# A change to a kernel

A Trainium2 kernel in raw Bass. Each change is traced through the code before it is run; then its result is given, and at the end why.

## The inputs

From the reference program:

~~~python
kernel_name = 'mk_audio_tower_d1_tok_audfeat512_r4_ed8c6d'
~~~

The reference program's inputs, by name, type and shape:

~~~text
x: float32 [64, 375, 128]
L0_tok_W_in: float32 [4, 128, 128]
L0_tok_b_in: float32 [4, 128]
L0_tok_W_out: float32 [4, 128, 128]
L0_tok_b_out: float32 [4, 128]
L0_tok_core_diag: float32 [5, 128]
L0_attn_Q: float32 [8, 128, 128]
L0_attn_V: float32 [8, 128, 16]
L0_ffn_gate_w: float32 [8, 128]
L0_ffn_w1: float32 [8, 512, 128]
L0_ffn_w2: float32 [8, 128, 512]
L0_ffn_w3: float32 [8, 512, 128]
L0_ffn_sw1: float32 [512, 128]
L0_ffn_sw2: float32 [128, 512]
~~~

## The kernel

This version passes the check below. Parts that the changes do not touch are left out, as marked.

~~~python
from contextlib import ExitStack
import concourse.bass as bass
from concourse import mybir
F32 = mybir.dt.float32
BF16 = mybir.dt.bfloat16
I32 = mybir.dt.int32
U32 = mybir.dt.uint32
ALU = mybir.AluOpType
ACT = mybir.ActivationFunctionType
AX = mybir.AxisListType
D = 128
BATCH = 64
# ... lines 13 to 22 stand in the diff
HD = 16
VW = 32
E = 8
INNER = 512
NC = INNER // 128
TOKENS = BATCH * TOK
# ... lines 29 to 31 left out
IDW = D + 4
# ... lines 33 to 39 left out
SHARED_UP = ((PAIRS, 0), (PAIRS, 4), (PAIRS, 6), (PAIRS, 8), (PAIRS, 11), (PAIRS + 1, 2))
SHARED_DOWN = ((PAIRS, 4), (PAIRS, 7), (PAIRS, 9), (PAIRS + 1, 1), (PAIRS + 1, 5))
# ... lines 42 to 49 stand in the diff
        eng.wait_ge(sem, count)
def wait_apart(eng, sem, count, met):
# ... lines 52 to 54 left out
    wait(eng, sem, count)
def iterations(eng, step):
    for it in range(-2, FIRST_FULL):
# ... lines 58 to 62 left out
    for it in range(FIRST_FULL + 2 * turns, PAIRS + 2):
        step(it, it % 2)
def tiles(eng, step, ready=None):
# ... lines 66 to 69 left out
    with eng.Fori(1, TILES // LISTED - 1) as turn:
        for n in range(LISTED):
            step(turn * LISTED + n, n, turn)
    for t in range((TILES // LISTED - 1) * LISTED, TILES):
# ... lines 74 to 79 stand in the diff
    ctx = ExitStack()
    with ctx:
        def sb(name, shape, dt=F32):
            return ctx.enter_context(nc.sbuf_tensor(name, shape, dt))
        def sem(name):
            return ctx.enter_context(nc.semaphore(name))
# ... lines 86 to 92 left out
        q_sb = sb("q_sb", [128, HEADS, D])
        v_sb = sb("v_sb", [128, HEADS * HD])
        gate_sb = sb("gate_sb", [128, E])
        wide = sb("wide", [128, 2 * E * INNER])
        up_w = [sb(f"up_w{i}", [128, 2, INNER]) for i in range(SLOTS)]
        w2_sb = sb("w2_sb", [128, E * INNER])
        sw1_sb = sb("sw1_sb", [128, INNER])
        sw2_sb = sb("sw2_sb", [128, INNER])
        ident = sb("ident", [128, 128])
        before = sb("before", [128, 128], BF16)
# ... lines 103 to 109 stand in the diff
        x_sq = sb("x_sq", [128, 2, FRAMES])
        xl = [sb(f"xl{i}", [128, 2, FRAMES]) for i in range(LAYERS)]
# ... lines 112 to 118 stand in the diff
        mv1 = sb("mv1", [128, RT, 2])
# ... lines 120 to 138 stand in the diff
        h2 = [r[:, :, IDW:IDW + D] for r in rows]
        pad_row = sb("pad_row", [128, IDW])
        st2 = sb("st2", [128, RT, 6])
# ... lines 142 to 148 stand in the diff
        top_f = sb("top_f", [128, RT])
# ... lines 150 to 177 left out
        z_flat = [z[i][:, :, :].rearrange("p a n -> p (a n)") for i in range(LAYERS + 1)]
        got = [z_flat[i][:, 0:IDW] for i in range(BANKED)]
        xgT = [xn[:, i, :] for i in range(2)]
# ... lines 181 to 190 stand in the diff
        pT0_ps, pT1_ps, pv_ps, d_ps = bank
        mix_ps, b_ps = side_ps[:, 0:512], side_ps[:, 512:1024]
        up_ps = (pT0_ps, pT1_ps, score_ps[:, 0:512], score_ps[:, 512:1024])
        y_ps = (d_ps, b_ps)
# ... lines 195 to 201 stand in the diff
            return a * 16 + u - (1 if isinstance(a, int) and a < 2 and u > 0 else 0)
        def last_pair(c):
            return isinstance(c, int) and c == PAIRS - 1
# ... lines 205 to 218 stand in the diff
            "gp_const", "dve_const", "core_ready",
            "xin_loaded", "x_squared", "mix_mm", "mix_act", "z0_act", "squared", "z_added", "pooled_ok",
            "hT_tr", "h_out", "stat1", "mean1", "var1_eps", "rstd1_ok", "xn_ok", "xn_tr", "xnT_ok",
            "qx_mm", "qx_ok", "xv_mm", "xv_ok", "h_kept",
            "score_mm", "max_ok", "exp_ok", "pT_tr", "pTA_ok", "pTB_ok", "pv_mm", "oT_ok", "oT_tr",
            "rden_ok", "attn_ok", "h2_ok", "stat2", "mean2", "var2_eps", "rstd2_ok", "xn2_ok",
            "xn2_tr", "xn2T_ok", "gate_mm", "logits_ok", "top_ok", "topi_ok", "topf_ok",
            "istop_ok", "chosen_ok", "rank_mm", "place_ok", "placeof_ok", "placef_ok", "placei_ok",
            "next_ok", "ids_stepped", "ids_ok", "pad_ok", "padded",
            "table_step", "table_ok",
            "h2_stored", "xn2T_stored", "up_weights", "sh_mm", "gelu_ok", "ysh_mm", "base_ok", "w1_ok", "w3_ok",
            "up_mm", "x_tr", "xgT_ok", "tanh_ok", "gate_ok", "hid_ok",
            "tile_ids_ok", "down_mm", "res_ok")}
        xs_in = [sem(f"xs_in{i}") for i in range(XS)]
        base_in = [sem(f"base_in{i}") for i in range(BASES)]
        scattered = [sem(f"scattered{i}") for i in range(2)]
        base_stored = [sem(f"base_stored{i}") for i in range(BASES)]
        got_in = [sem(f"got_in{i}") for i in range(BANKED)]
        stored = [sem(f"stored{i}") for i in range(RES)]
        block = ctx.enter_context(nc.Block())
        @block.sync
        def _(sp):
            sp.dma_start(w_in_sb[:, :, :], w_in).then_inc(s["mixer_weights"], 16)
            sp.dma_start(xin[:, :, :], xT[:, 0:2 * FRAMES].rearrange("p (a n) -> p a n", a=2)).then_inc(s["xin_loaded"], 16)
            sp.dma_start(q_sb[:, :, :], q_w).then_inc(s["attn_weights"], 16)
            sp.dma_start(v_sb[:, :], v_w).then_inc(s["attn_weights"], 16)
            sp.dma_start(gate_sb[:, :], gate_w).then_inc(s["attn_weights"], 16)
            sp.dma_start(w2_sb[:, :], w2).then_inc(s["expert_weights"], 16)
            sp.dma_start(sw1_sb[:, :], sw1).then_inc(s["shared_weights"], 16)
            sp.dma_start(sw2_sb[:, :], sw2).then_inc(s["shared_weights"], 16)
            sp.wait_ge(s["filled"], 1)
            sp.dma_start(sorted_rows[E * CAP:E * CAP + 128, :], pad_row[:, :]).then_inc(s["dummy_rows"], 16)
# ... lines 251 to 268 stand in the diff
            def step(it, par):
                a, d = it + 2, it - 1
                nxt = a + 1
                if runs(a) and (not isinstance(nxt, int) or nxt < PAIRS):
                    wait(sp, s["mix_mm"], a * 16 + 2)
                    wait(sp, s["x_squared"], a * 2 + 2)
                    src = xT[:, bass.ds(nxt * (2 * FRAMES), 2 * FRAMES)]
                    sp.dma_start(xin[:, :, :], src.rearrange("p (a n) -> p a n", a=2)).then_inc(s["xin_loaded"], 16)
                if isinstance(it, int) and it == PAIRS:
# ... lines 278 to 280 left out
                    for k in range(2):
# ... lines 282 to 292 stand in the diff
                    sp.wait_ge(s["z0_act"], PAIRS * 2)
# ... lines 294 to 298 left out
                        load_base(k)
# ... lines 300 to 307 stand in the diff
                    part = slice(k // 2 * INNER, k // 2 * INNER + INNER)
# ... lines 309 to 315 stand in the diff
                    for par in range(2):
                        sp.wait_ge(scattered[par], 8 * PAIRS * RT)
                    sp.wait_ge(s["padded"], 16 * E)
# ... lines 319 to 325 stand in the diff
                    wait(sp, s["x_tr"], t + 1)
# ... lines 327 to 331 left out
        def _(gp):
            gp.memset(pad_row[:, 0:D], 0.0)
            gp.memset(pad_row[:, D:IDW], float(NO_ROW)).then_inc(s["filled"], 1)
# ... lines 335 to 341 stand in the diff
                    allow_small_or_imprecise_dtypes=True)
            gp.iota(expert_no[:, :], pattern=[[1, E]], base=0, channel_multiplier=0,
# ... lines 344 to 348 left out
            gp.iota(tile_no[:, :], pattern=[[1, TILES]], base=0, channel_multiplier=0,
                    allow_small_or_imprecise_dtypes=True).then_inc(s["gp_const"], 1)
            gp.wait_ge(s["gp_const"], 5)
            gp.affine_select(out=ident[:, :], in_=ident[:, :], compare_op=ALU.not_equal, fill=1.0,
# ... lines 353 to 365 stand in the diff
            def step(it, par):
                a, b, d, e = it + 2, it + 1, it - 1, it - 2
                for n in range(STEPS):
# ... lines 369 to 371 left out
                    if n == 3 and runs(b):
                        wait_apart(gp, s["mean1"], b * RT + RT, s["filled"])
                        gp.tensor_scalar(ve1[:, :], mv1[:, :, 1], EPS, None, ALU.add).then_inc(s["var1_eps"], 1)
# ... lines 375 to 423 left out
            def cast_ids(t, n, turn):
                if has(t):
                    wait_apart(gp, got_in[n % BANKED], (turn * (LISTED // BANKED) + n // BANKED + 1) * 16, s["filled"])
                    wait_apart(gp, stored[n % RES], (turn * (LISTED // RES) + n // RES) * 16, s["filled"])
                    gp.tensor_copy(tile_ids[n % RES][:, :], got[n % BANKED][:, D:D + 1]).then_inc(s["tile_ids_ok"], 1)
            def add_to_out(t, n, turn):
# ... lines 430 to 432 left out
                gp.indirect_dma_start(out, bass.IndirectOffsetOnAxis(ap=tile_ids[n % RES][:, :], axis=0),
                                      res[n % RES][:, :], None, bounds_check=ROWS - 1,
# ... lines 435 to 441 stand in the diff
            act.dma_start(core_sb[:, :], core).then_inc(s["core_loaded"], 16)
# ... lines 443 to 449 left out
            def mixer_tanh(a, u):
# ... lines 451 to 454 left out
                dst = z[i + 1] if outer else xl[i]
                bias = b_out_sb if outer else b_in_sb
                act.activation(dst[:, h, :], mix_bank(a, u)[:, 0:FRAMES], ACT.Tanh, bias=bias[:, i:i + 1])\
                   .then_inc(s["mix_act"], 1)
            def step(it, par):
                a, b, c, d = it + 2, it + 1, it, it - 1
                for n in range(STEPS):
                    hp, m = divmod(n, 3)
                    q, two = (d, 3) if hp == 0 else (c, hp - 1)
                    if m == 1 and runs(q):
                        wait(act, s["pT_tr"], (q * 4 + two) * 3 + 2)
                        act.activation(pT0[:, 2 * two:2 * two + 2, 1, :],
                                       probs_T_bank(3 * two + 1)[:, 0:COLS].rearrange("p (h n) -> p h n", h=2),
# ... lines 468 to 494 stand in the diff
                    if runs(a) and n in (7, 8):
# ... lines 496 to 499 left out
                    if n == 10 and runs(b):
                        wait(act, s["h_out"], b + 1)
# ... lines 502 to 513 stand in the diff
                if has(t):
                    w = act.value_load(tab_w[0:1, bass.ds(t, 1)], min_val=0, max_val=(E - 1) * INNER)
                    wait(act, s["up_mm"], (t - SLOTS) * 2 + 2)
                    act.activation(up_w[n % SLOTS][:, 0, :], w1_sb[:, bass.ds(w, INNER)], ACT.Copy)\
                       .then_inc(s["w1_ok"], 1)
# ... lines 519 to 539 left out
        def _(dve):
            dve.memset(ones[:, :], 1.0)
# ... lines 542 to 547 stand in the diff
                dve.memset(xv[p][:, :, :, 0:HD], 0.0)
# ... lines 549 to 572 stand in the diff
                wait_apart(dve, s[stat], n * RT + RT, s["gp_const"])
# ... lines 574 to 580 stand in the diff
                dve.tensor_tensor(attn[:, :, :], tr[:, :, 0:HD],
                                  rden[:, :].rearrange("p (n o) -> p n o", o=1).to_broadcast([128, RT * 4, HD]),
                                  ALU.mult).then_inc(s["attn_ok"], 1)
# ... lines 584 to 590 stand in the diff
                                  ALU.add).then_inc(s["h2_ok"], 1)
            def pool(b, h):
# ... lines 593 to 596 left out
                dve.tensor_tensor(pooled[:, h * HALF:h * HALF + TOK], pairs[:, :, 0], pairs[:, :, 1],
                                  ALU.add).then_inc(s["pooled_ok"], 1)
            def qx_copy(b, j, p):
                wait(dve, s["qx_mm"], b * 8 + j + 1)
                src = b_ps[:, 0:COLS].rearrange("p (b n) -> p b n", b=2)
# ... lines 602 to 610 stand in the diff
                for t in range(RT):
                    dve.max(top[:, t, :], logits[:, t, :]).then_inc(s["top_ok"], 1)
                wait_apart(dve, s["top_ok"], e * RT + RT, s["gp_const"])
# ... lines 614 to 626 left out
            def place_rows(e, par):
# ... lines 628 to 634 left out
                dve.tensor_tensor(next_place[:, :], next_place[:, :], d_ps[:, RT * E:RT * E + E],
                                  ALU.add).then_inc(s["next_ok"], 1)
# ... lines 637 to 639 left out
                dve.tensor_reduce(place_f[:, :], place_of[:, :, :], AX.X, ALU.add).then_inc(s["placef_ok"], 1)
                wait(dve, s["placef_ok"], e + 1)
                wait(dve, scattered[par], (e - par) * (RT * 8))
                dve.tensor_tensor(place_i[par][:, :], place_f[:, :], pad_far[:, :], ALU.add)\
# ... lines 644 to 661 stand in the diff
                    hp, m = divmod(n, 3)
                    q, two = (d, 3) if hp == 0 else (c, hp - 1)
                    if isinstance(it, int) and (it, n) in ADDED:
                        add_shared(ADDED.index((it, n)))
                    if m == 0 and runs(q):
                        wait(dve, s["pT_tr"], (q * 4 + two) * 3 + 1)
                        dve.tensor_copy(pT0[:, 2 * two:2 * two + 2, 0, :],
                                        probs_T_bank(3 * two)[:, 0:COLS].rearrange("p (h n) -> p h n", h=2))\
# ... lines 670 to 676 stand in the diff
                        dve.tensor_copy(logits[:, :, :], d_ps[:, 0:RT * E].rearrange("p (t e) -> p t e", t=RT))\
# ... lines 678 to 709 left out
                    if n == 9 and runs(d):
                        wait(dve, s["rstd2_ok"], d + 1)
                        wait(dve, scattered[1 - par], (d - 1 + par) * (RT * 8))
                        for t in range(RT):
                            dve.tensor_scalar(rows[1 - par][:, t, 0:D], h2[1 - par][:, t, :], mv2[:, t, 0:1],
                                              rstd2[:, t:t + 1], ALU.subtract, ALU.mult).then_inc(s["xn2_ok"], 1)
# ... lines 716 to 720 left out
# ... lines 721 to 727 stand in the diff
# ... lines 728 to 739 left out
            for lo, hi in ((0, LISTED), (LISTED, TILES)):
                def over_tiles(ap):
                    return ap.rearrange("p (o e) -> p o e", o=1).to_broadcast([1, hi - lo, E])
                part = slice(lo, hi)
# ... lines 744 to 753 left out
                done(dve.tensor_tensor(t_row3[:, part], t_row2[:, part], t_row[:, part], ALU.add))
                dve.tensor_scalar(tab_row[:, part], t_row3[:, part], float(E * REGION), None, ALU.min)\
# ... lines 756 to 762 stand in the diff
                if has(t):
                    w = dve.value_load(tab_w[0:1, bass.ds(t, 1)], min_val=0, max_val=(E - 1) * INNER)
                    wait(dve, s["up_mm"], (t - SLOTS) * 2 + 2)
                    dve.tensor_copy(up_w[n % SLOTS][:, 1, :], w3_sb[:, bass.ds(w, INNER)]).then_inc(s["w3_ok"], 1)
# ... lines 767 to 778 left out
            def step2(t, n, turn):
                up_copy(t + 2, n + 2)
                hidden(t + 1, n + 1)
                wait(dve, stored[n % RES], (turn * (LISTED // RES) + n // RES) * 16)
                wait(dve, s["down_mm"], t + 1)
                dve.tensor_copy(res[n % RES][:, :], y_ps[n % 2][:, 0:D])\
# ... lines 785 to 791 stand in the diff
        def _(pe):
# ... lines 793 to 807 left out
            def three_transposes(dst, src, done):
                for t in range(RT):
                    tr = pe.transpose(dst(t), src(t), ident[:, :])
# ... lines 811 to 822 left out
            def queries(b, j, p):
                if j == 0:
                    wait(pe, s["xnT_ok"], b + 1)
                    if isinstance(b, int) and b == 0:
                        pe.wait_ge(s["attn_weights"], 48)
# ... lines 828 to 843 stand in the diff
                hp, m = divmod(n, 3)
                if m == 0:
                    wait(pe, s["qx_ok"], c * 8 + 2 * hp + 2)
# ... lines 847 to 851 left out
                out = scores_in(c, n)
# ... lines 853 to 877 stand in the diff
                wait(pe, s["pTB_ok"], (q * 4 + 2 * g + 2) * 2)
                wait(pe, s["oT_ok"], q * 2 + g)
                for half in range(2):
                    cols = slice(half * HALF, half * HALF + HALF)
                    for j in range(4):
                        h = 4 * g + j
                        pe.matmul(pv_ps[32 * j:32 * j + VW, cols], xv[p][:, half, h, :],
# ... lines 885 to 892 stand in the diff
                three_transposes(lambda t: d_ps[:, t * 128:t * 128 + 128],
                                 lambda t: oT[:, g, t * 128:t * 128 + 128], s["oT_tr"])
# ... lines 895 to 907 left out
            def shared_up(k):
# ... lines 909 to 911 left out
                pe.wait_ge(xs_in[k % XS], (k // XS + 1) * 16)
# ... lines 913 to 919 stand in the diff
                    pe.wait_ge(s["pTA_ok"], PAIRS * 4)
                    pe.wait_ge(s["pTB_ok"], PAIRS * 8)
# ... lines 922 to 933 stand in the diff
                a, b, c, d, e = it + 2, it + 1, it, it - 1, it - 2
                for n in range(STEPS):
                    hp, m = divmod(n, 3)
                    q, two = (d, 3) if hp == 0 else (c, hp - 1)
# ... lines 938 to 985 left out
                    if n == 0 and runs(e):
                        wait(pe, s["xn2T_ok"], e + 1)
                        for t in range(RT):
                            g = pe.matmul(d_ps[:, t * E:t * E + E], xn2T[:, t * 128:t * 128 + 128],
# ... lines 990 to 998 stand in the diff
                    pe.wait_ge(got_in[n % BANKED], (turn * (LISTED // BANKED) + n // BANKED + 1) * 16)
                    wait(pe, s["xgT_ok"], t)
                    pe.transpose(pv_ps[:, 0:128], got[n % BANKED][:, 0:D], ident[:, :]).then_inc(s["x_tr"], 1)
            def up(t, n):
                if not has(t):
# ... lines 1004 to 1013 stand in the diff
                    for c in range(NC):
# ... lines 1015 to 1018 left out
            def step2(t, n, turn):
# ... lines 1020 to 1024 left out
                for c in range(NC):
                    m = pe.matmul(y_ps[n % 2][:, 0:D], hidT[n % 2][:, c * 128:c * 128 + 128],
# ... lines 1027 to 1035 stand in the diff
            tiles(pe, step2)
# ... lines 1037 to 1070 left out
~~~

## The check

Each version is built for the chip and then run in the instruction-level simulator with its race detector on. The run must end, and the outputs must be finite and agree with the reference within bounds. A version can fail by a data race, a semaphore race, a deadlock, NaN or inf, wrong values, a read of memory that it has not written, or a refusal by the build. The simulator fills memory that was never written with NaN and refuses most reads of bytes that still belong to an earlier tile. The race detector takes semaphore waits and drains, with what follows from them, as order. Queue order serves between TensorE's matmuls and transposes, except in the row-tile case below; on another engine it does not order a compute instruction's write after an earlier compute instruction's read, whatever the distance. It also counts as data races, when nothing orders them, two engines on one PSUM bank and 32-partition quadrant, reads included; two matmuls from different row tiles of one tiling mode into one bank and quadrant; and two Pool instructions in which different Q7 cores both read or both write the same 16 partitions, the cores being counted from each operand's start partition. A wait on an engine's compute instruction covers its earlier compute instructions. Most reads of SBUF or PSUM bytes last written under another tensor's name are refused, padding included.

## Change 1, to the kernel above

~~~diff
--- before.py
+++ after.py
@@ -13,10 +13,13 @@
 FRAMES = 374
 TOK = FRAMES // 2
 PAIRS = BATCH // 2
-HALF = 192
+HALF = TOK
 COLS = 2 * HALF
-RT = COLS // 128
+RT = -(-COLS // 128)
+PADDED = RT * 128
 M1 = TOK - 128
+TAILS = 2 * M1
+MAIN2 = 128 + TAILS
 LAYERS = 4
 HEADS = 8
 STEPS = 12
@@ -42,8 +45,10 @@
 ADDED = ((PAIRS, 5), (PAIRS, 8), (PAIRS + 1, 0), (PAIRS + 1, 3))
 SLOTS = 2
 XS = 4
+DENSE = -(-TOKENS // PADDED)
+LAST = TOKENS - (DENSE - 1) * PADDED
 BASES = 4
-FIRST_ROWS = PAIRS - 6
+FIRST_ROWS = DENSE - 6
 RES = 4
 def wait(eng, sem, count):
     if not (isinstance(count, int) and count <= 0):
@@ -74,6 +79,10 @@
         step(t, t % LISTED, t // LISTED)
 def has(tile):
     return not isinstance(tile, int) or 0 <= tile < TILES
+def dense_cols(k):
+    return LAST if k == DENSE - 1 else PADDED
+def pairs_of(k):
+    return -(-(k * PADDED + dense_cols(k)) // COLS)
 def runs(pair):
     return not isinstance(pair, int) or 0 <= pair < PAIRS
 def tower(nc, xT, w_in, b_in, w_out, b_out, core, q_w, v_w, gate_w, w1, w3, w2, sw1, sw2, out):
@@ -103,7 +112,7 @@
         ones = sb("ones", [128, 128], BF16)
         minus_half = sb("minus_half", [128, RT])
         expert_no = sb("expert_no", [128, E])
-        valid_hi = sb("valid_hi", [128, RT])
+        tail_of = sb("tail_of", [128, 2])
         valid = sb("valid", [128, RT])
         pad_far = sb("pad_far", [128, RT])
         xin = sb("xin", [128, 2, FRAMES])
@@ -112,7 +121,7 @@
         sq = [sb(f"sq{i}", [128, 2, FRAMES]) for i in range(LAYERS)]
         z = [sb(f"z{i}", [128, 2, FRAMES]) for i in range(LAYERS + 1)]
         z_sum = sb("z_sum", [128, 2, FRAMES])
-        pooled = sb("pooled", [128, COLS])
+        pooled = sb("pooled", [128, PADDED])
         h_raw = sb("h_raw", [128, RT, D])
         h_res = [sb(f"h_res{i}", [128, RT, D]) for i in range(2)]
         st1 = sb("st1", [128, RT, 6])
@@ -120,19 +129,19 @@
         ve1 = sb("ve1", [128, RT])
         rstd1 = sb("rstd1", [128, RT])
         xn = sb("xn", [128, RT, D])
-        xnT = [sb(f"xnT{i}", [128, COLS]) for i in range(2)]
+        xnT = [sb(f"xnT{i}", [128, 2 * MAIN2]) for i in range(2)]
         QX = HEADS * COLS
-        qx = [wide[:, i * QX:i * QX + QX].rearrange("p (h b n) -> p h b n", h=HEADS // 2, b=2) for i in range(2)]
+        qx = [wide[:, i * QX:i * QX + QX].rearrange("p (i b n) -> p i b n", i=HEADS // 2, b=2) for i in range(2)]
         xv = [sb(f"xv{i}", [128, 2, HEADS, VW]) for i in range(2)]
         xv_tail = [sb(f"xv_tail{i}", [128, 2, HEADS, VW]) for i in range(2)]
         neg_max = sb("neg_max", [128, 4, 2])
         prob = [wide[:, 2 * QX:2 * QX + 3 * COLS].rearrange("p (r n) -> p r n", r=3),
                 sb("prob1", [128, 3, COLS])]
         w1_sb, w3_sb = wide[:, 0:E * INNER], wide[:, E * INNER:2 * E * INNER]
-        pT0 = sb("pT0", [128, HEADS, 2, HALF])
-        pT0_flat = pT0[:, :, :, :].rearrange("p h b n -> p (h b n)")
+        pT0_flat = sb("pT0", [128, 2 * NC * PADDED])
+        pT0 = pT0_flat[:, 0:HEADS * COLS].rearrange("p (h b n) -> p h b n", h=HEADS, b=2)
         pT1 = sb("pT1", [128, HEADS, HALF])
-        oT = sb("oT", [128, 2, COLS])
+        oT = sb("oT", [128, 2, 2 * MAIN2])
         rden = sb("rden", [128, RT * 4])
         attn = sb("attn", [128, RT * 4, HD])
         rows = [sb(f"rows{i}", [128, RT, IDW + D]) for i in range(2)]
@@ -142,7 +151,7 @@
         mv2 = sb("mv2", [128, RT, 2])
         ve2 = sb("ve2", [128, RT])
         rstd2 = sb("rstd2", [128, RT])
-        xn2T = sb("xn2T", [128, COLS])
+        xn2T = sb("xn2T", [128, PADDED])
         logits = sb("logits", [128, RT, E])
         top = sb("top", [128, RT, 8])
         top_i = sb("top_i", [128, RT, 8], U32)
@@ -181,10 +190,10 @@
         res = [h_raw[:, i, :] for i in range(RT)] + [h_res[0][:, 0, :]]
         half_tanh, gate_u, *hidT = (
             m[:, :, :].rearrange("p a n -> p (a n)")[:, 0:INNER] for m in sq)
-        xs = [m[:, :, :].rearrange("p a n -> p (a n)")[:, 0:COLS] for m in sq]
+        xs = [m[:, :, :].rearrange("p a n -> p (a n)")[:, 0:PADDED] for m in sq]
         base = [m.rearrange("p (t n) -> p t n", t=RT)
-                for m in (z_flat[LAYERS][:, 0:COLS], z_sum[:, :, :].rearrange("p a n -> p (a n)")[:, 0:COLS],
-                          pooled[:, :], xnT[0][:, :])]
+                for m in (z_flat[LAYERS][:, 0:PADDED], z_sum[:, :, :].rearrange("p a n -> p (a n)")[:, 0:PADDED],
+                          pooled[:, :], xnT[0][:, 0:PADDED])]
         bank = [ctx.enter_context(nc.psum_tensor(f"bank{i}", [128, 512], F32)) for i in range(4)]
         score_ps = ctx.enter_context(nc.psum_tensor("score_ps", [128, 1024], F32))
         side_ps = ctx.enter_context(nc.psum_tensor("side_ps", [128, 1024], F32))
@@ -195,7 +204,8 @@
         sh_ps = (score_ps[:, 0:512], score_ps[:, 512:1024], mix_ps, b_ps)
         ysh_ps = (pT0_ps, pT1_ps)
         def shared_of(k, c):
-            return pT0_flat[:, (4 * (k % 2) + c) * COLS:(4 * (k % 2) + c + 1) * COLS]
+            at = (NC * (k % 2) + c) * PADDED
+            return pT0_flat[:, at:at + dense_cols(k)]
         def mix_bank(a, u):
             return pT0_ps if isinstance(a, int) and a < 2 and u % 2 else mix_ps
         def mix_free(a, u):
@@ -205,14 +215,20 @@
         def scores_in(c, n):
             ps = side_ps if last_pair(c) and n % 4 >= 2 else score_ps
             at = 512 * (n % 2)
-            return ps[:, at:at + 2 * TOK].rearrange("p (t n) -> p t n", t=2)
+            return ps[0:score_rows(n), at:at + 2 * TOK].rearrange("p (t n) -> p t n", t=2)
+        def score_rows(n):
+            return TAILS if n % 3 == 1 else 128
+        def tails_of(cols):
+            return cols[:, 128:MAIN2]
         def scores_free(c, n):
             return c * STEPS + n - (3 if last_pair(c) and n >= 4 else 1)
+        def mains_of(cols):
+            return cols.rearrange("p (b n) -> p b n", b=2)[:, :, 0:128]
         def probs_T_bank(n):
             return pT0_ps if n % 2 == 0 else pT1_ps
         sorted_rows = nc.dram_tensor("sorted_rows", (E * CAP + 128, IDW), F32, kind="Internal").ap()
-        h2_store = nc.dram_tensor("h2_store", (PAIRS * COLS, D), F32, kind="Internal").ap()
-        xn2T_store = nc.dram_tensor("xn2T_store", (PAIRS * 128, COLS), F32, kind="Internal").ap()
+        h2_store = nc.dram_tensor("h2_store", (TOKENS, D), F32, kind="Internal").ap()
+        xn2T_store = nc.dram_tensor("xn2T_store", (128, TOKENS), F32, kind="Internal").ap()
         s = {n: sem(n) for n in (
             "mixer_weights", "biases", "core_loaded", "attn_weights", "expert_weights", "shared_weights",
             "filled", "dummy_rows",
@@ -251,18 +267,22 @@
             def load_xs(k):
                 if k >= XS:
                     sp.wait_ge(s["sh_mm"], (k - XS) * NC + NC)
-                sp.wait_ge(s["xn2T_stored"], (k + 1) * 16)
-                sp.dma_start(xs[k % XS], xn2T_store[k * 128:k * 128 + 128, :]).then_inc(xs_in[k % XS], 16)
+                sp.wait_ge(s["xn2T_stored"], pairs_of(k) * 16)
+                n = dense_cols(k)
+                sp.dma_start(xs[k % XS][:, 0:n], xn2T_store[:, k * PADDED:k * PADDED + n]).then_inc(xs_in[k % XS], 16)
+            def in_rows(buffer, k):
+                return buffer if k < DENSE - 1 else buffer[0:LAST, 0, :]
+            def in_store(store, k):
+                part = store[k * PADDED:k * PADDED + dense_cols(k), :]
+                return part.rearrange("(t p) x -> p t x", t=RT) if k < DENSE - 1 else part
             def load_base(k):
                 if k >= BASES:
                     sp.wait_ge(base_stored[k % BASES], k // BASES * 16)
-                sp.wait_ge(s["h2_stored"], (k + 1) * 16)
-                sp.dma_start(base[k % BASES], h2_store[k * COLS:(k + 1) * COLS, :].rearrange("(t p) x -> p t x", t=RT))\
-                  .then_inc(base_in[k % BASES], 16)
+                sp.wait_ge(s["h2_stored"], pairs_of(k) * 32)
+                sp.dma_start(in_rows(base[k % BASES], k), in_store(h2_store, k)).then_inc(base_in[k % BASES], 16)
             def store_base(k):
                 sp.wait_ge(s["base_ok"], k + 1)
-                sp.dma_start(out[k * COLS:(k + 1) * COLS, :].rearrange("(t p) x -> p t x", t=RT), base[k % BASES])\
-                  .then_inc(base_stored[k % BASES], 16)
+                sp.dma_start(in_store(out, k), in_rows(base[k % BASES], k)).then_inc(base_stored[k % BASES], 16)
             def load_rows(t, n):
                 place_t = sp.value_load(tab_row[0:1, bass.ds(t, 1)], min_val=0, max_val=E * REGION)
                 sp.dma_start(got[n % BANKED], sorted_rows[bass.ds(place_t * 128, 128), :]).then_inc(got_in[n % BANKED], 16)
@@ -282,11 +302,12 @@
                         load_base(k + 2)
                         load_xs(k + XS)
                 if runs(d):
-                    wait(sp, s["h2_ok"], d * 2 + 2)
-                    sp.dma_start(h2_store[bass.ds(d * COLS, COLS), :].rearrange("(t p) x -> p t x", t=RT), h2[1 - par])\
+                    wait(sp, s["xn2T_ok"], d + 1)
+                    sp.dma_start(h2_store[bass.ds(d * COLS, 256), :].rearrange("(t p) x -> p t x", t=2),
+                                 h2[1 - par][:, 0:2, :]).then_inc(s["h2_stored"], 16)
+                    sp.dma_start(h2_store[bass.ds(d * COLS + 256, COLS - 256), :], h2[1 - par][0:COLS - 256, 2, :])\
                       .then_inc(s["h2_stored"], 16)
-                    wait(sp, s["xn2T_ok"], d + 1)
-                    sp.dma_start(xn2T_store[bass.ds(d * 128, 128), :], xn2T[:, :]).then_inc(s["xn2T_stored"], 16)
+                    sp.dma_start(xn2T_store[:, bass.ds(d * COLS, COLS)], xn2T[:, 0:COLS]).then_inc(s["xn2T_stored"], 16)
                 if isinstance(it, int) and it == PAIRS - 2:
                     sp.wait_ge(s["mix_mm"], PAIRS * 16)
                     sp.wait_ge(s["x_squared"], PAIRS * 2)
@@ -300,8 +321,8 @@
             iterations(sp, step)
             sp.wait_ge(s["score_mm"], PAIRS * STEPS)
             sp.wait_ge(s["pT_tr"], PAIRS * STEPS)
-            for k in range(PAIRS):
-                if 2 <= k < PAIRS - XS:
+            for k in range(DENSE):
+                if 2 <= k < DENSE - XS:
                     load_xs(k + XS)
                 if k < 2 * E:
                     w_sb, w_up = (w1_sb, w1) if k % 2 == 0 else (w3_sb, w3)
@@ -309,7 +330,7 @@
                     sp.dma_start(w_sb[:, part], w_up[:, part]).then_inc(s["up_weights"], 16)
                 if k > 0:
                     store_base(k - 1)
-                if 2 <= k < PAIRS - 2:
+                if 2 <= k < DENSE - 2:
                     load_base(k + 2)
                 if k == FIRST_ROWS:
                     sp.wait_ge(s["dummy_rows"], 16)
@@ -319,7 +340,7 @@
                     sp.wait_ge(s["table_ok"], 4)
                     for t in range(BANKED):
                         load_rows(t, t)
-            store_base(PAIRS - 1)
+            store_base(DENSE - 1)
             def more_rows(t, n, turn):
                 if has(t + BANKED):
                     wait(sp, s["tile_ids_ok"], t + 1)
@@ -335,7 +356,7 @@
             gp.memset(ident[:, :], 0.0).then_inc(s["gp_const"], 1)
             gp.memset(before[:, :], 1.0).then_inc(s["gp_const"], 1)
             gp.memset(valid[:, :], 1.0).then_inc(s["gp_const"], 1)
-            gp.memset(valid_hi[:, :], 0.0).then_inc(s["gp_const"], 1)
+            gp.memset(tail_of[:, :], 1.0).then_inc(s["gp_const"], 1)
             gp.iota(row_no[:, :], pattern=[[0, 1]], base=0, channel_multiplier=1,
                     allow_small_or_imprecise_dtypes=True)
             gp.iota(ids_f[:, :], pattern=[[128, RT]], base=0, channel_multiplier=1,
@@ -353,13 +374,13 @@
                              base=0, pattern=[[-1, 128]], channel_multiplier=1).then_inc(s["gp_const"], 1)
             gp.affine_select(out=before[:, :], in_=before[:, :], compare_op=ALU.is_gt, fill=0.0,
                              base=0, pattern=[[1, 128]], channel_multiplier=-1).then_inc(s["gp_const"], 1)
-            gp.affine_select(out=valid[:, 1:2], in_=valid[:, 1:2], compare_op=ALU.is_ge, fill=0.0,
+            gp.affine_select(out=valid[:, RT - 1:RT], in_=valid[:, RT - 1:RT], compare_op=ALU.is_ge, fill=0.0,
+                             base=COLS - 256 - 1, pattern=[[0, 1]], channel_multiplier=-1)
+            gp.affine_select(out=tail_of[:, 0:1], in_=tail_of[:, 0:1], compare_op=ALU.is_ge, fill=0.0,
                              base=M1 - 1, pattern=[[0, 1]], channel_multiplier=-1)
-            gp.affine_select(out=valid[:, 2:3], in_=valid[:, 2:3], compare_op=ALU.is_ge, fill=0.0,
-                             base=HALF + TOK - 257, pattern=[[0, 1]], channel_multiplier=-1)
-            gp.affine_select(out=valid_hi[:, 1:2], in_=valid_hi[:, 1:2], compare_op=ALU.is_gt, fill=1.0,
-                             base=HALF - 128, pattern=[[0, 1]], channel_multiplier=-1).then_inc(s["gp_const"], 1)
-            gp.wait_ge(s["dve_const"], 3)
+            gp.affine_select(out=tail_of[:, 1:2], in_=tail_of[:, 1:2], compare_op=ALU.is_ge, fill=0.0,
+                             base=-M1, pattern=[[0, 1]], channel_multiplier=1).then_inc(s["gp_const"], 1)
+            gp.wait_ge(s["dve_const"], 2)
             def square(a, i, h):
                 wait(gp, s["mix_act"], a * 16 + 4 * i + h + 1)
                 gp.tensor_tensor(sq[i][:, h, :], xl[i][:, h, :], xl[i][:, h, :], ALU.mult).then_inc(s["squared"], 1)
@@ -435,7 +456,7 @@
                                       oob_is_err=False, compute_op=ALU.add).then_inc(stored[n % RES], 16)
             cast_ids(0, 0, 0)
             for slot in base_stored:
-                gp.wait_ge(slot, 16 * PAIRS // BASES)
+                gp.wait_ge(slot, 16 * DENSE // BASES)
             tiles(gp, add_to_out)
         @block.scalar
         def _(act):
@@ -468,27 +489,28 @@
                                        ACT.Copy).then_inc(s["pTB_ok"], 1)
                     if m == 2 and runs(q):
                         wait(act, s["pT_tr"], (q * 4 + two) * 3 + 3)
-                        act.activation(pT1[:, 2 * two:2 * two + 2, :],
-                                       probs_T_bank(3 * two + 2)[:, 0:COLS].rearrange("p (h n) -> p h n", h=2),
+                        act.activation(pT1[0:TAILS, 2 * two:2 * two + 2, :],
+                                       probs_T_bank(3 * two + 2)[0:TAILS, 0:COLS].rearrange("p (h n) -> p h n", h=2),
                                        ACT.Copy).then_inc(s["pTB_ok"], 1)
                     if runs(a) and m != 1:
                         mixer_tanh(a, 4 * hp + (0 if m == 0 else 3))
                     if n == 3 and runs(b):
                         wait(act, s["hT_tr"], b + 1)
                         wait(act, s["h_kept"], b)
-                        act.activation(h_raw[:, :, :], b_ps[:, 0:COLS].rearrange("p (t n) -> p t n", t=RT), ACT.Copy,
+                        act.activation(h_raw[:, :, :], b_ps[:, 0:PADDED].rearrange("p (t n) -> p t n", t=RT), ACT.Copy,
                                        scale=1.0 / (2 * (LAYERS + 1))).then_inc(s["h_out"], 1)
                     if n == 6 and runs(b):
                         wait(act, s["xn_tr"], b + 1)
-                        act.activation(xnT[1 - par][:, :], b_ps[:, 0:COLS], ACT.Copy).then_inc(s["xnT_ok"], 1)
+                        act.activation(xnT[1 - par][:, 0:COLS], b_ps[:, 0:COLS], ACT.Copy).then_inc(s["xnT_ok"], 1)
                     if runs(c):
                         if m == 0:
                             wait(act, s["pT_tr"], (c * 4 + hp - 1) * 3)
                         wait(act, s["max_ok"], c * STEPS + n + 1)
                         for t in range(2):
                             row, half = (2, t) if m == 1 else (t, m // 2)
-                            e = act.activation(prob[hp % 2][:, row, half * HALF:half * HALF + TOK],
-                                               scores_in(c, n)[:, t, :], ACT.Exp, bias=neg_max[:, n % 4, t:t + 1])
+                            e = act.activation(prob[hp % 2][0:score_rows(n), row, half * HALF:half * HALF + TOK],
+                                               scores_in(c, n)[:, t, :], ACT.Exp,
+                                               bias=neg_max[0:score_rows(n), n % 4, t:t + 1])
                         e.then_inc(s["exp_ok"], 1)
                     if runs(a) and m != 2:
                         mixer_tanh(a, 4 * hp + 1 + m)
@@ -502,12 +524,12 @@
                         wait(act, s["h2_ok"], (b - 1) * 2)
                         act.activation(h_res[1 - par][:, :, :], h_raw[:, :, :], ACT.Copy).then_inc(s["h_kept"], 1)
             iterations(act, step)
-            for k in range(PAIRS):
+            for k in range(DENSE):
                 if k >= 2:
                     act.wait_ge(s["ysh_mm"], k - 1)
                 for c in range(NC):
                     act.wait_ge(s["sh_mm"], k * NC + c + 1)
-                    act.activation(shared_of(k, c), sh_ps[c][:, 0:COLS], ACT.Gelu).then_inc(s["gelu_ok"], 1)
+                    act.activation(shared_of(k, c), sh_ps[c][:, 0:dense_cols(k)], ACT.Gelu).then_inc(s["gelu_ok"], 1)
             act.wait_ge(s["up_weights"], 32 * E)
             act.wait_ge(s["table_ok"], 4)
             def up_copy(t, n):
@@ -542,6 +564,7 @@
             dve.memset(minus_half[:, :], -0.5)
             dve.memset(zero8[:, :], 0.0)
             dve.memset(pooled[:, :], 0.0)
+            dve.memset(oT[:, :, :], 1.0)
             for r in rows:
                 dve.memset(r[:, :, D:IDW], 0.0)
             for p in range(2):
@@ -549,24 +572,20 @@
                 dve.memset(xv[p][:, :, :, HD:HD + 1], 1.0)
                 dve.memset(xv[p][:, :, :, HD + 1:VW], 0.0)
                 dve.memset(xv_tail[p][:, :, :, :], 0.0)
-                dve.memset(prob[p][:, :, TOK:HALF], 0.0)
-                dve.memset(prob[p][:, :, HALF + TOK:COLS], 0.0)
             dve.memset(rden[:, :], 0.0).then_inc(s["dve_const"], 1)
-            dve.wait_ge(s["dve_const"], 1)
-            for p in range(2):
-                for b in range(2):
-                    dve.memset(xv_tail[p][64 * b:64 * b + 64, b, :, HD:HD + 1], 1.0)
             dve.wait_ge(s["core_ready"], 1)
             dve.wait_ge(s["core_loaded"], 32)
             for i in range(LAYERS):
                 w = dve.tensor_scalar(w_out_c[:, i, :], w_out_sb[:, i, :], core_abs[:, i + 1:i + 2], None, ALU.mult)
             w.then_inc(s["core_ready"], 1)
             dve.wait_ge(s["gp_const"], 8)
-            dve.tensor_tensor(valid[:, :], valid[:, :], valid_hi[:, :], ALU.add).then_inc(s["dve_const"], 1)
-            dve.wait_ge(s["dve_const"], 2)
+            dve.wait_ge(s["dve_const"], 1)
+            for p in range(2):
+                for b in range(2):
+                    dve.tensor_copy(xv_tail[p][:, b, :, HD], tail_of[:, b:b + 1].to_broadcast([128, HEADS]))
             dve.tensor_scalar(pad_far[:, :], valid[:, :], -float(NO_ROW), float(NO_ROW), ALU.mult, ALU.add)\
                .then_inc(s["dve_const"], 1)
-            dve.wait_ge(s["dve_const"], 3)
+            dve.wait_ge(s["dve_const"], 2)
             def layernorm(src, st, mv, stat, mean, n):
                 for t in range(RT):
                     dve.bn_stats(st[:, t, :], src[t]).then_inc(s[stat], 1)
@@ -574,7 +593,7 @@
                 for t in range(RT):
                     dve.bn_aggr(mv[:, t, :], st[:, t, :]).then_inc(s[mean], 1)
             def merge(pair, g, p):
-                tr = d_ps[:, 0:COLS].rearrange("p (n v) -> p n v", v=VW)
+                tr = d_ps[:, 0:PADDED].rearrange("p (n v) -> p n v", v=VW)
                 wait(dve, s["oT_tr"], pair * 2 + g + 1)
                 dve.reciprocal(rden[:, :], tr[:, :, HD]).then_inc(s["rden_ok"], 1)
                 wait(dve, s["rden_ok"], pair * 2 + g + 1)
@@ -584,7 +603,7 @@
                 wait(dve, s["attn_ok"], pair * 2 + g + 1)
                 wait(dve, s["h_kept"], pair + 1)
                 if g == 0:
-                    wait(dve, s["h2_stored"], (pair - 1) * 16)
+                    wait(dve, s["h2_stored"], (pair - 1) * 32)
                 dve.tensor_tensor(h2[p][:, :, 64 * g:64 * g + 64],
                                   h_res[p][:, :, 64 * g:64 * g + 64],
                                   attn[:, :, :].rearrange("p (t h) v -> p t (h v)", t=RT),
@@ -602,9 +621,8 @@
                 dve.tensor_copy(qx[p][:, j // 2, :, HALF * (j % 2):HALF * (j % 2) + HALF], src).then_inc(s["qx_ok"], 1)
             def weighted_copy(g):
                 src = pv_ps[:, 0:COLS].rearrange("p (b n) -> p b n", b=2)
-                dst = oT[:, g, :].rearrange("p (t n) -> p t n", t=RT)
-                dve.tensor_copy(dst[:, 0::2, :], src[:, :, 0:128])
-                dve.tensor_copy(dst[:, 1, :].rearrange("p (b n) -> p b n", b=2), src[:, :, 128:HALF])\
+                dve.tensor_copy(mains_of(oT[:, g, :]), src[:, :, 0:128])
+                dve.tensor_copy(tails_of(oT[:, g, :]).rearrange("p (b n) -> p b n", b=2), src[:, :, 128:HALF])\
                    .then_inc(s["oT_ok"], 1)
             def choose(e):
                 wait_apart(dve, s["logits_ok"], e + 1, s["gp_const"])
@@ -644,18 +662,21 @@
                    .then_inc(s["placei_ok"], 1)
             def values_copy(c, p):
                 wait(dve, s["xv_mm"], c + 1)
-                heads = b_ps[:, 0:384].rearrange("p (c h v) -> p c h v", c=3, h=HEADS)
+                heads = b_ps[:, 0:PADDED].rearrange("p (c h v) -> p c h v", c=3, h=HEADS)
                 dve.tensor_copy(xv[p][:, :, :, 0:HD], heads[:, 0::2, :, :])
                 for half in range(2):
-                    x = dve.tensor_copy(xv_tail[p][64 * half:64 * half + 64, half, :, 0:HD],
-                                        heads[64 * half:64 * half + 64, 1, :, :])
+                    x = dve.tensor_scalar(xv_tail[p][0:TAILS, half, :, 0:HD], heads[0:TAILS, 1, :, :],
+                                          tail_of[0:TAILS, half:half + 1], None, ALU.mult)
                 x.then_inc(s["xv_ok"], 1)
             def add_shared(k):
                 y = ysh_ps[k % 2]
                 dve.wait_ge(base_in[k % BASES], (k // BASES + 1) * 16)
                 dve.wait_ge(s["ysh_mm"], k + 1)
-                dve.tensor_tensor(base[k % BASES], base[k % BASES],
-                                  y[:, 0:COLS].rearrange("p (t n) -> p t n", t=RT), ALU.add).then_inc(s["base_ok"], 1)
+                if k < DENSE - 1:
+                    sums, part = base[k % BASES], y[:, 0:PADDED].rearrange("p (t n) -> p t n", t=RT)
+                else:
+                    sums, part = base[k % BASES][0:LAST, 0, :], y[0:LAST, 0:D]
+                dve.tensor_tensor(sums, sums, part, ALU.add).then_inc(s["base_ok"], 1)
             def step(it, par):
                 b, c, d, e = it + 1, it, it - 1, it - 2
                 for n in range(STEPS):
@@ -670,7 +691,7 @@
                            .then_inc(s["pTA_ok"], 1)
                     if runs(c):
                         wait(dve, s["score_mm"], c * STEPS + n + 1)
-                        dve.tensor_reduce(neg_max[:, n % 4, :], scores_in(c, n), AX.X, ALU.max, negate=True)\
+                        dve.tensor_reduce(neg_max[0:score_rows(n), n % 4, :], scores_in(c, n), AX.X, ALU.max, negate=True)\
                            .then_inc(s["max_ok"], 1)
                     if n == 1 and runs(e):
                         wait(dve, s["gate_mm"], e + 1)
@@ -721,7 +742,7 @@
                     if n == 11 and runs(d):
                         wait(dve, s["xn2_tr"], d + 1)
                         wait(dve, s["xn2T_stored"], d * 16)
-                        dve.tensor_copy(xn2T[:, :], d_ps[:, 0:COLS]).then_inc(s["xn2T_ok"], 1)
+                        dve.tensor_copy(xn2T[:, :], d_ps[:, 0:PADDED]).then_inc(s["xn2T_ok"], 1)
             iterations(dve, step)
             n = 0
             def done(ins):
@@ -756,7 +777,7 @@
                    .then_inc(s["table_ok"], 1)
                 dve.tensor_scalar(tab_w[:, part], t_exp[:, part], float(E - 1), float(INNER), ALU.min, ALU.mult)\
                    .then_inc(s["table_ok"], 1)
-            for k in range(len(ADDED) + 1, PAIRS - 1):
+            for k in range(len(ADDED) + 1, DENSE - 1):
                 add_shared(k)
             dve.wait_ge(s["up_weights"], 32 * E)
             def up_copy(t, n):
@@ -785,7 +806,7 @@
                    .then_inc(s["res_ok"], 1)
             up_copy(0, 0)
             up_copy(1, 1)
-            add_shared(PAIRS - 1)
+            add_shared(DENSE - 1)
             hidden(0, 0)
             tiles(dve, step2)
         @block.tensor
@@ -828,16 +849,16 @@
                 else:
                     wait(pe, s["qx_ok"], b * 8 + j)
                 out = b_ps[:, 0:COLS].rearrange("p (b n) -> p b n", b=2)
-                left, main = (128, 0) if j % 2 == 0 else (0, 64)
-                pe.matmul(out[:, :, main:main + 128], q_sb[:, j, :],
-                          xnT[p][:, :].rearrange("p (t n) -> p t n", t=RT)[:, 0::2, :], start=True, stop=True)
-                pe.matmul(out[:, :, left:left + 64], q_sb[:, j, :],
-                          xnT[p][:, 128:256].rearrange("p (b n) -> p b n", b=2), start=True, stop=True)\
+                tail, main = (128, 0) if j % 2 == 0 else (0, M1)
+                pe.matmul(out[:, :, main:main + 128], q_sb[:, j, :], mains_of(xnT[p][:, :]), start=True, stop=True)
+                pe.matmul(out[:, :, tail:tail + M1], q_sb[:, j, :],
+                          tails_of(xnT[p]).rearrange("p (b n) -> p b n", b=2), start=True, stop=True)\
                   .then_inc(s["qx_mm"], 1)
             def values(c, p):
                 wait(pe, s["qx_ok"], c * 8 + 8)
-                for t in range(RT):
-                    v = pe.matmul(b_ps[:, t * 128:t * 128 + 128], xnT[p][:, t * 128:t * 128 + 128], v_sb[:, :],
+                x = xnT[p]
+                for t, keys in enumerate((x[:, 0:128], tails_of(x), x[:, MAIN2:COLS])):
+                    v = pe.matmul(b_ps[0:TAILS if t == 1 else 128, t * 128:t * 128 + 128], keys, v_sb[:, :],
                                   start=True, stop=True)
                 v.then_inc(s["xv_mm"], 1)
             def scores_of(c, n, p):
@@ -853,25 +874,27 @@
                 for t in range(2):
                     half = t if m == 1 else m // 2
                     if m == 1:
-                        q = qx[p][:, hp, half, 128:256]
+                        q = tails_of(qx[p][:, hp, half, :])
                     else:
-                        q = qx[p][:, hp, half, 256 * t:256 * t + 128]
+                        q = qx[p][:, hp, half, MAIN2 * t:MAIN2 * t + 128]
                     v = pe.matmul(out[:, t, :], q, xnT[p][:, half * HALF:half * HALF + TOK], start=True, stop=True)
                 v.then_inc(s["score_mm"], 1)
             def main_T(q, hp, half):
                 wait(pe, s["exp_ok"], q * STEPS + 3 * hp + 2 + half)
                 wait(pe, s["pTB_ok"], (q * 4 + hp) * 2 + half - 1)
-                probs_T(hp, half, 256 * half)
+                probs_T(hp, half, lambda cols: cols[:, MAIN2 * half:MAIN2 * half + 128])
             def tails_T(q, hp):
                 wait(pe, s["exp_ok"], q * STEPS + 3 * hp + 3)
                 wait(pe, s["pTA_ok"], q * 4 + hp + 1)
-                probs_T(hp, 2, 128)
-            def probs_T(hp, turn, first):
+                probs_T(hp, 2, tails_of)
+            def probs_T(hp, turn, keys_of):
                 p = prob[hp % 2]
-                dst = probs_T_bank(3 * hp + turn)[:, 0:COLS].rearrange("p (h n) -> p h n", h=2)
+                dst = probs_T_bank(3 * hp + turn)[0:TAILS if turn == 2 else 128, 0:COLS]\
+                    .rearrange("p (h n) -> p h n", h=2)
                 for h in range(2):
-                    pe.transpose(dst[:, h, 0:128], p[:, h, first:first + 128], ident[:, :])
-                pe.transpose(dst[:, :, 128:HALF], p[:, 2, first:first + 128], ident[:, :]).then_inc(s["pT_tr"], 1)
+                    pe.transpose(dst[:, h, 0:128], keys_of(p[:, h, :]), ident[:, :])
+                pe.transpose(dst[:, :, 128:HALF], keys_of(p[0:TAILS, 2, :]), ident[0:TAILS, 0:TAILS])\
+                  .then_inc(s["pT_tr"], 1)
             def weighted(q, g, p):
                 wait(pe, s["xv_ok"], q + 1)
                 wait(pe, s["pTA_ok"], q * 4 + 2 * g + 2)
@@ -885,8 +908,8 @@
                                   pT0[:, h, half, :], start=True, stop=False)
                     for j in range(4):
                         h = 4 * g + j
-                        v = pe.matmul(pv_ps[32 * j:32 * j + VW, cols], xv_tail[p][:, half, h, :],
-                                      pT1[:, h, :], start=False, stop=True)
+                        v = pe.matmul(pv_ps[32 * j:32 * j + VW, cols], xv_tail[p][0:TAILS, half, h, :],
+                                      pT1[0:TAILS, h, :], start=False, stop=True)
                 v.then_inc(s["pv_mm"], 1)
             def heads_T(q, g):
                 wait(pe, s["oT_ok"], q * 2 + g + 1)
@@ -913,7 +936,7 @@
                 for c in range(NC):
                     if k > 0:
                         pe.wait_ge(s["gelu_ok"], (k - 1) * NC + c + 1)
-                    pe.matmul(sh_ps[c][:, 0:COLS], sw1_sb[:, c * 128:c * 128 + 128], xs[k % XS],
+                    pe.matmul(sh_ps[c][:, 0:dense_cols(k)], sw1_sb[:, c * 128:c * 128 + 128], xs[k % XS][:, 0:dense_cols(k)],
                               start=True, stop=True).then_inc(s["sh_mm"], 1)
             def shared_down(k):
                 if k == 0:
@@ -922,12 +945,12 @@
                 elif k >= 2:
                     pe.wait_ge(s["base_ok"], k - 1)
                 y = ysh_ps[k % 2]
-                for t in range(RT):
+                for at in range(0, dense_cols(k), 128):
+                    n = min(128, dense_cols(k) - at)
                     for c in range(NC):
-                        if t == 0:
+                        if at == 0:
                             pe.wait_ge(s["gelu_ok"], k * NC + c + 1)
-                        m = pe.matmul(y[:, t * 128:t * 128 + 128],
-                                      shared_of(k, c)[:, t * 128:t * 128 + 128],
+                        m = pe.matmul(y[0:n, at:at + 128], shared_of(k, c)[:, at:at + n],
                                       sw2_sb[:, c * 128:c * 128 + 128], start=(c == 0), stop=(c == NC - 1))
                 m.then_inc(s["ysh_mm"], 1)
             def step(it, par):
@@ -990,9 +1013,9 @@
                                           gate_sb[:, :], start=True, stop=True)
                         g.then_inc(s["gate_mm"], 1)
             iterations(pe, step)
-            for k in range(len(SHARED_UP), PAIRS):
+            for k in range(len(SHARED_UP), DENSE):
                 shared_up(k)
-                if k < PAIRS - 1:
+                if k < DENSE - 1:
                     shared_down(k - 1)
             def rows_T(t, n, turn):
                 if has(t):
@@ -1004,10 +1027,10 @@
                     return
                 wait(pe, s["xgT_ok"], t + 1)
                 if isinstance(t, int) and t == 0:
-                    pe.wait_ge(s["gelu_ok"], PAIRS * NC)
-                    pe.wait_ge(s["base_ok"], PAIRS - 1)
+                    pe.wait_ge(s["gelu_ok"], DENSE * NC)
+                    pe.wait_ge(s["base_ok"], DENSE - 1)
                 if isinstance(t, int) and t == 1:
-                    pe.wait_ge(s["base_ok"], PAIRS)
+                    pe.wait_ge(s["base_ok"], DENSE)
                 wait(pe, s["hid_ok"], t - 1)
                 for i, ok in enumerate(("w1_ok", "w3_ok")):
                     wait(pe, s[ok], t + 1)
@@ -1027,9 +1050,9 @@
                                   w2_sb[:, bass.ds(w + c * 128, 128)], start=(c == 0), stop=(c == NC - 1))
                 m.then_inc(s["down_mm"], 1)
             rows_T(0, 0, 0)
-            shared_down(PAIRS - 2)
+            shared_down(DENSE - 2)
             rows_T(1, 1, 0)
-            shared_down(PAIRS - 1)
+            shared_down(DENSE - 1)
             pe.wait_ge(s["expert_weights"], 16)
             pe.wait_ge(s["table_ok"], 4)
             up(0, 0)
~~~

### Trace

**1. The diff, in order.**
- Constants: HALF 192→187, COLS 384→374, RT = 3, PADDED = 384, M1 = 59, TAILS = 118, MAIN2 = 246. TOKENS = 11968, so DENSE = 32 and LAST = 11968 − 31·384 = 64.
- Helpers `dense_cols` and `pairs_of`. Buffers `tail_of` (for `valid_hi`), `pooled`, `xnT` and `oT` (492 columns), `qx`, `xn2T`, and `pT0_flat` (3072 columns) with `pT0` a view of its first 2992.
- `xs`, `base`, `shared_of`, `scores_in`, `mains_of`, `tails_of`; DRAM stores packed by token.
- SP: loads and stores in DENSE chunks; h2 stored by two DMAs (32 per pair), after `xn2T_ok`.
- Pool: masks, `dve_const` 3→2. ACT: 118-row tails, gelu width.
- DVE: oT memset, tail ones, `weighted_copy`, `values_copy`, `add_shared`. PE: queries, values, transposes, weighted, shared matmuls.

**2. Masks and constants.** Do the counts hold? The first five `gp_const` increments now include `tail_of` for `valid_hi`. Then ident, before and `tail_of[:, 1:2]` make 8, which DVE awaits. `valid[:, 2]` keeps p ≤ 117, and 256 + 118 = 374. `tail_of[:, 0]` is 1 for p ≤ 58 and `tail_of[:, 1]` for p ≥ 59. `dve_const` has two increments, at rden and `pad_far`; Pool waits for 2. The ones copy follows `dve.wait_ge(s["dve_const"], 1)`, which covers the xv_tail memset. These close.

**3. Query layout.** Does qx keep main and tail queries apart? For even j, main goes to 0..127 and tail to 128..186. For odd j, tail goes to 0..58 and main to 59..186, placed at +187. The row is main 0..127, both tails 128..245, main 246..373, matching `MAIN2 * t` and `tails_of`. `mains_of(xnT)` over 492 columns takes 0..127 and 246..373, all inside the 374 written. `wide` needs 5984 + 1122 = 7106 of 8192 columns.

**4. Scores, probabilities, transposes.** For m = 1 the stationary operand has 118 columns; scores, `neg_max` and prob row 2 use partitions 0..117. Both halves fill prob columns 0..373, so the removed zero memsets have no reader. The tail transpose reads `[0:118]` with a 118×118 identity into `[.., 2, 59]`. Tail-key transposes write 118 partitions; ACT copies 118; the matmul contracts 118. No unwritten row is read.

**5. Weighted output.** Main columns land at oT 0..127 and 246..373, tails at 128..245: natural token order. `heads_T` for t = 2 reads columns 256..383, and 374..383 hold `dve.memset(oT[:, :, :], 1.0)`. Their reciprocal is 1 and they are finite. In `values`, 246:374 is 128 keys, and the tail multiply reads only 118 rows. pooled columns 374..383 stay zero from the memset.

**6. DRAM stores.** The pair's 256 + 118 rows are stored, and the counts are 32 per pair. `merge` waits `(pair - 1) * 32`, meaning stores 0..pair−2, the previous users of that h2 buffer. `xn2T_ok` follows h2_ok in DVE order, so it covers h2. Is a chunk loaded too early? `pairs_of(0)` = 2, `pairs_of(3)` = 5, `pairs_of(5)` = 7, `pairs_of(30)` = `pairs_of(31)` = 32. Chunks 0 to 5 load from iteration 30 or later, when pairs to at least 29 have been issued; the rest load after the loop. No cycle arises.

**7. Last chunk.** k = 31: xs[3] and base[3] take 64 columns or rows, sh_ps 64 columns, y `[0:64, 0:128]`, one `at` turn. The add uses `[0:LAST, 0, :]`. Pool waits 16·32/4 = 128 per base. The declaration of `out` is left out; the text settles nothing against it.

**8. pT0 against shared_of.** The gelu output reuses pT0 storage. Does each slice still free up in time?
- Before: `shared_of(k, c)` began at (4(k%2)+c)·384, and one head occupied 2·192 = 384. Chunk 0 covered exactly heads 0..3, chunk 1 exactly heads 4..7.
- After: a head occupies 374. Head 4 occupies 1496..1869. `at = (NC * (k % 2) + c) * PADDED` gives chunk 0, c = 3 the range 1152..1535.
- Columns 1496..1535, 40 columns of `pT0[:, 4, 0, :]`, now belong to both.

**9. Who orders that overlap?** The reader is `weighted(31, 1)`, whose first matmul has h = 4, half = 0. It waits for `pTB_ok` ≥ (31·4+4)·2 = 256, the last tail copy of pair 31. ACT makes that copy at (32, 2), since `q, two = (d, 3) if hp == 0`.
The writer is ACT's gelu for k = 0, c = 3. Its waits are `s["sh_mm"], k * NC + c + 1` = 4, with no ysh_mm wait because `k >= 2` fails. `shared_up(0)` stands at SHARED_UP's `(PAIRS, 0)`.
The exact PE lines placing `weighted` (938–985) are left out. Their waits bound the placement: it needs the tails transpose of hp = 3, which needs `exp_ok` 384 and `pTA_ok` 128, whose DVE copy stands at (32, 0). The three m-slots used by DVE and ACT suggest the transposes run through n = 2, with `weighted` from n = 3, before shared_up(1) at (32, 4). The old exact split by head groups fits that placement.

**10. Another chain to ACT?** ACT's own posting of `pTB_ok` 256 releases PE's read, then ACT proceeds. In iterations 32 and 33 the printed work for runs(a), runs(b) and runs(c) is absent; only pair 31's copies remain for d. The `h2_ok` wait is under b, which does not run. ACT therefore reaches gelu having waited on pT_tr 384 and sh_mm 4. With sh_mm 4 before `weighted(31, 1)` on PE, neither covers its reads. The write of columns 1496..1535 and the PE read are unordered. The Trainium skill's overview, "Trainium Architecture — The Big Picture", says engines run in parallel and synchronise only through semaphores, so nothing else orders them.

**11. The neighbours.** Chunk 0, c = 0..2 ends at 1151, in heads 0..3, read by `weighted(31, 0)`, which the step-31 waits allow before shared_up(0). Chunk 1 starts at 1536, inside head 4 and beyond, behind shared_up(1) at (32, 4). Chunk 2 onward waits for ysh_mm. Only chunk 0, c = 3 lost its cover.

**12. Weighing.** Layout, masks, counts and the short chunk close. The fault is the write-after-read between ACT's gelu (k = 0, c = 3) and PE's matmul on head 4 of pair 31, resting on the hidden position of `weighted`, which its waits place after (32, 0). A race detector should report it whatever the timing. The forecast is a data race.

Verdict before the run: it fails with a data race (chance of passing: 17 in 100).

### Result

The version failed with a semaphore race.

~~~text
SemaphoreRace: DVE (I-4918) waits for semaphore $171 h2_stored >= 32, which can be met by SP (I-76) (incremented it to 32) and also by SP (I-83) (incremented it to 64): on hardware the wait may pass after either.
~~~

## Trying a fix

The message: DVE's `h2_stored` wait for 32, `merge(2, 0)`'s `(pair - 1) * 32`, can be met by SP's I-76 (to 32) or I-83 (to 64), evidently the second stores of pairs 0 and 1. The change set this off by splitting the store: `COLS - 256` is 118 rows, whose largest divisor up to 16 is 2. Such a DMA spans two engines, its other 14 increments being posted at once, so nothing puts I-83 after pair 0's 16-engine store. A repair can order each pair's stores after the previous pair's; an SP wait does so for `merge` and `load_base` alike. Steps 8 to 10's overlap remains: chunk 0's fourth gelu reaches head 4. ACT needs `pv_mm` at `PAIRS * 2`; PE's placement is likely, its lines being left out.

~~~diff
--- before.py
+++ after.py
@@ -304,4 +304,5 @@
                 if runs(d):
                     wait(sp, s["xn2T_ok"], d + 1)
+                    wait(sp, s["h2_stored"], d * 32)
                     sp.dma_start(h2_store[bass.ds(d * COLS, 256), :].rearrange("(t p) x -> p t x", t=2),
                                  h2[1 - par][:, 0:2, :]).then_inc(s["h2_stored"], 16)
@@ -530,4 +531,6 @@
                 for c in range(NC):
                     act.wait_ge(s["sh_mm"], k * NC + c + 1)
+                    if k == 0 and c == NC - 1:
+                        act.wait_ge(s["pv_mm"], PAIRS * 2)
                     act.activation(shared_of(k, c), sh_ps[c][:, 0:dense_cols(k)], ACT.Gelu).then_inc(s["gelu_ok"], 1)
             act.wait_ge(s["up_weights"], 32 * E)
~~~

With SP waiting for `d * 32`, pair d's increments follow everything that any wait for `d * 32` counts, so the reported race closes; those DMAs are already issued, so no cycle arises. The ACT wait orders chunk 0's fourth gelu after the last `weighted`. It would deadlock only if `shared_up(1)` preceded that `weighted`, which the old head split makes unlikely. Another fault hidden by the early stop, in the left-out lines or the short last chunk, is the main risk. Chance of passing: 73 in 100.

The patched version passed the check.

The reported race is gone and no other was found; no chip ran the patched version. The first hunk cures it: each pair's h2 stores are now issued only after the previous pair's have completed, so the two can no longer overlap. "Nothing puts I-83 after pair 0's 16-engine store" is too strong: DVE's `xn2T_stored` wait likely does on a chip. The ACT wait rests on a guess at PE's left-out lines; no run tested it alone, so neither its need nor its cure is proven.

## Why change 1 failed

The deciding rule is the check's, and the Trainium skill's DMA page supports it: DMAs in flight on one semaphore can fill each other's count. An increment that a wait does not count is safe when ordered after that wait or after the increments that it counted.

Before the change each pair posted once, by a DMA over 128 partitions. Successive stores then used the same 16 engines, each of whose strongly ordered increments follows its earlier ones; with DVE's `xn2T_stored` wait, that likely protected the shared semaphore.

Harm on a chip is unclear. Pair 1's stores follow `wait(dve, s["xn2T_stored"], d * 16)`, which awaits a 128-partition DMA issued after pair 0's h2 stores. By the DMA page's strongly ordered increments, that likely covers them. Not run.

The trace in hindsight. Step 6 went wrong: "`merge` waits `(pair - 1) * 32`, meaning stores 0..pair−2". It took a total as proof of which DMAs had finished. Listing the posts (16, 32, 48, 64) and asking what keeps pair 1's two behind pair 0's completion would have raised the question: SP does not wait on `h2_stored` between pair 0's stores and pair 1's. The split was noted in step 1, and the 256 and 118 rows in step 6, but neither the effect on the shared semaphore nor the number of engines that 118 rows use was tested. Step 12 then repeated that the counts close.

Steps 8 to 11 described a different fault. Their arithmetic holds: head 4 starts at 1496 and chunk 0, c = 3 ends at 1535. The patched version orders that overlap with a wait on `pv_mm`. No run reported it, and it would arise only near pair 31, while the reported wait is at pair 2. So even if real, it was ranked before an earlier fault.

To carry over. When a change alters the DMAs that share a semaphore, their number or the engines they use, check for each wait that every increment it does not count is ordered after the wait or after the increments it counts; a correct total does not say which DMAs supplied it.
